# A change to a kernel

A Trainium2 kernel in Tile. Each change is traced through the code before it is run; then its result is given, and at the end why.

## The inputs

From the reference program:

~~~python
kernel_name = 'mk_cond_seq_d2_seqx_r2_c47fb6'
~~~

The reference program's inputs, by name, type and shape:

~~~text
x: float32 [32, 128, 512]
cond_1024: float32 [32, 512]
mask_BxS_bk0: bool [32, 128]
L0_cond_ada_w: float32 [512, 1536]
L0_cond_ada_b: float32 [1536]
L0_cond_ssm_w1: float32 [512, 512]
L0_cond_ssm_b1: float32 [512]
L0_cond_ssm_w2: float32 [512, 512]
L0_cond_ssm_b2: float32 [512]
L0_cond_bwd_w1: float32 [512, 512]
L0_cond_bwd_b1: float32 [512]
L0_cond_bwd_w2: float32 [512, 512]
L0_cond_bwd_b2: float32 [512]
L0_cond_ffada_w: float32 [512, 1536]
L0_cond_ffada_b: float32 [1536]
L0_cond_ff_w1: float32 [512, 1024]
L0_cond_ff_b1: float32 [1024]
L0_cond_ff_w2: float32 [1024, 512]
L0_cond_ff_b2: float32 [512]
L1_cond_ln1_w: float32 [512]
L1_cond_ln1_b: float32 [512]
L1_cond_ln2_w: float32 [512]
L1_cond_ln2_b: float32 [512]
L1_cond_wq: float32 [512, 512]
L1_cond_bq: float32 [512]
L1_cond_wk: float32 [512, 512]
L1_cond_bk: float32 [512]
L1_cond_wv: float32 [512, 512]
L1_cond_bv: float32 [512]
L1_cond_wo: float32 [512, 512]
L1_cond_bo: float32 [512]
L1_cond_wt_attn: float32 [512, 1024]
L1_cond_bt_attn: float32 [1024]
L1_cond_wt_ffn: float32 [512, 1024]
L1_cond_bt_ffn: float32 [1024]
L1_cond_w1: float32 [512, 2048]
L1_cond_b1: float32 [2048]
L1_cond_w2: float32 [2048, 512]
L1_cond_b2: float32 [512]
~~~

## The kernel

This version passes the check below. Parts that the changes do not touch are left out, as marked.

~~~python
import math
from contextlib import ExitStack
import concourse.bass as bass
import concourse.tile as tile
from concourse import mybir
from concourse.masks import make_identity
from concourse._compat import with_exitstack
F32 = mybir.dt.float32
FPR = mybir.dt.float32r
I32 = mybir.dt.int32
BF16 = mybir.dt.bfloat16
U8 = mybir.dt.uint8
U32 = mybir.dt.uint32
AF = mybir.ActivationFunctionType
ALU = mybir.AluOpType
AX = mybir.AxisListType
PSUM = bass.MemoryType.PSUM
DRAM = bass.MemoryType.DRAM
B, S, D = 32, 128, 512
NH, HD = 16, 32
EARLY = 6
LAG = 2
NOSLOT = 8192.0
@with_exitstack
def tile_kernel(ctx: ExitStack, tc: tile.TileContext, a: dict, out: bass.AP):
    nc = tc.nc
    P = 128
    cp = ctx.enter_context(tc.tile_pool(name="const", bufs=1))
    wp = ctx.enter_context(tc.tile_pool(name="w", bufs=40))
    rawp = ctx.enter_context(tc.tile_pool(name="raw", bufs=4))
    xp = ctx.enter_context(tc.tile_pool(name="x", bufs=8))
    sp = ctx.enter_context(tc.tile_pool(name="tmp", bufs=2))
    sm = ctx.enter_context(tc.tile_pool(name="small", bufs=3))
    dp = ctx.enter_context(tc.tile_pool(name="dram", bufs=1, space=DRAM))
    psy = ctx.enter_context(tc.tile_pool(name="psy", bufs=4, space=PSUM))
    psh = ctx.enter_context(tc.tile_pool(name="psh", bufs=2, space=PSUM))
    pst = ctx.enter_context(tc.tile_pool(name="pst", bufs=2, space=PSUM))
    uid = [0]
    mark = {}
    NOSYNC = mybir.DependencyInfo(mybir.DependencyClass.NoSync, mybir.DependencyReason.DATA)
    SYNC = mybir.DependencyInfo(mybir.DependencyClass.Sync, mybir.DependencyReason.DATA)
    def nm(s):
        uid[0] += 1
        return f"{s}_{uid[0]}"
    x_src = [a["x"][b] for b in range(B)]
    def load_x(src, b):
        t = xp.tile([P, D], F32, tag="x", name=nm("x"))
        nc.sync.dma_start(t, src[b])
        return t
    ident = cp.tile([P, P], F32, name="ident")
    make_identity(nc, ident)
    cond = sp.tile([P, D], F32, tag="xh", name="cond")
    nc.sync.dma_start(cond[:B, :], a["cond_1024"])
    abc = tc.alloc_tile_pool(name="abc", bufs=1, reuse_waits="tile")
    mrow = abc.tile([B, P // 4], I32, name="mrow")
    nc.scalar.dma_start(mrow, a["mask_BxS_bk0"])
    mrowf = abc.tile([B, P], F32, name="mrowf")
    nc.vector.tensor_copy(mrowf, mrow.bitcast(U8))
    ones = abc.tile([P, P], F32, name="ones")
    nc.vector.memset(ones, 1.0)
    upper = abc.tile([P, P], F32, name="upper")
    nc.gpsimd.affine_select(upper, ones, pattern=[[1, P]], compare_op=ALU.is_ge, fill=0.0, base=0,
                            channel_multiplier=-1)
    upper_s = abc.tile([B, B], F32, name="upper_s")
    nc.gpsimd.affine_select(upper_s, ones[:B, :B], pattern=[[1, B]], compare_op=ALU.is_ge, fill=0.0, base=-1,
                            channel_multiplier=-1)
    iota_i = sp.tile([P, 4, P], I32, tag="nf", name="iota_i", bufs=3)[:, 0, :]
    nc.gpsimd.iota(iota_i, pattern=[[1, P]], base=0, channel_multiplier=0)
    iota128 = abc.tile([P, P], F32, name="iota128")
    nc.vector.tensor_copy(iota128, iota_i)
    seg_i = abc.tile([P, 2, 4], I32, name="seg_i")
    nc.gpsimd.iota(seg_i, pattern=[[1, 2], [2, 4]], base=0, channel_multiplier=0)
    seg8 = abc.tile([P, 2, 4], F32, name="seg8")
    nc.vector.tensor_copy(seg8, seg_i)
    tok_i = abc.tile([P, 2, B], I32, name="tok_i")
    nc.gpsimd.iota(tok_i[:, 0, :], pattern=[[0, B]], base=0, channel_multiplier=1)
    nc.gpsimd.iota(tok_i[:, 1, :], pattern=[[1, B]], base=0, channel_multiplier=0)
    tok_sb = abc.tile([P, 2, B], BF16, name="tok_sb")
# ... lines 79 to 84 left out
    COL = {}
# ... lines 86 to 89 left out
    cols = cp.tile([P, nvec], F32, name="cols")
    def load_vecs():
        vrow = abc.tile([P, P], F32, name="vrow")
        for name, n in vec_rows:
            nc.sync.dma_start(vrow[COL[name] : COL[name] + n, :], a[name].rearrange("(n p) -> n p", p=P))
        pt = pst.tile([P, 4, P], F32, tag="t", name=nm("pt"))
        nc.tensor.transpose(pt[:, 0, :nvec], vrow[:nvec, :], ident[:nvec, :nvec])
        nc.vector.tensor_copy(cols, pt[:, 0, :nvec])
    last_row = [None]
    def row_bcast(pool, name, tag):
        t = pool.tile([P, D], F32, tag=tag, name=nm("row"), bufs=1)
        last_row[0] = nc.sync.dma_start(t, a[name].unsqueeze(0).to_broadcast([P, D]))
        return t
    mT = pst.tile([P, 4, P], F32, tag="t", name=nm("pt"))
    mTw = nc.tensor.transpose(mT[:, 0, :B], mrowf, ident[:B, :B])
    sil = sp.tile([P, D], F32, tag="xh", name="sil")
    nc.scalar.activation(sil[:B, :], cond[:B, :], AF.Silu)
    sT = cp.tile([P, 4, B], F32, name="sT")
    tT = cp.tile([P, 4, B], F32, name="tT")
    for src, dst in ((sil, sT), (cond, tT)):
        pt = pst.tile([P, 4, P], F32, tag="t", name=nm("pt"))
        for c in range(4):
            with tc.issue_after(mTw.ins):
                nc.tensor.transpose(pt[:, c, :B], src[:B, c * P : (c + 1) * P], ident[:B, :B])
        nc.vector.tensor_copy(dst, pt[:, :, :B])
    last_load = [None]
    def load_raw(src, kc, pool=None, tag="raw"):
        t = (pool or rawp).tile([P, D], F32, tag=tag, name=nm("raw"))
        last_load[0] = nc.sync.dma_start(t, src[kc * P : (kc + 1) * P, :])
        return t
    def ada_load(part, pool=None, tag="raw", wide=False):
        wn, _, _, cb = part
        src = a[wn][:, cb * D : (cb + 1) * D]
        if not wide:
            return [load_raw(src, kc, pool, tag) for kc in range(4)]
        t = pool.tile([P, 4, D], F32, tag=tag, name=nm("raw"))
        last_load[0] = nc.sync.dma_start(t, src.rearrange("(k p) n -> p k n", p=P))
        return [t[:, kc, :] for kc in range(4)]
    def ada_bias(parts):
        brow = sp.tile([P, D], F32, tag="xh", name=nm("brow"))
        for j, (wn, bn, lt, cb) in enumerate(parts):
            last_row[0] = nc.sync.dma_start(
                brow[32 * j : 32 * j + 32, :],
                a[bn][cb * D : (cb + 1) * D].unsqueeze(0).to_broadcast([32, D]),
            )
        return brow
    def ada_mm(parts, ws, steps=None, ps=None):
        if ps is None:
            ps = psy.tile([P, D], F32, tag="y", name=nm("ada"))
        for j, kc in steps or [(j, kc) for j in range(len(parts)) for kc in range(4)]:
            nc.tensor.matmul(
                ps[32 * j : 32 * j + 32, :], parts[j][2][:, kc, :], ws[j][kc],
                start=(kc == 0), stop=(kc == 3), tile_position=(0, 32 * j),
            )
        return ps
    def ada_emb(ps, brow, n, emb=None):
        if emb is None:
            emb = sp.tile([P, D], F32, tag="o", name=nm("emb"), bufs=3)
        nc.vector.tensor_tensor(emb[: 32 * n, :], ps[: 32 * n, :], brow[: 32 * n, :], ALU.add)
        return emb
    def ada_cols(emb, n):
        pt = pst.tile([P, 4, P], F32, tag="t", name=nm("pt"))
        for c in range(4):
            nc.tensor.transpose(
                pt[:, c, : 32 * n], emb[: 32 * n, c * P : (c + 1) * P], ident[: 32 * n, : 32 * n]
            )
        return pt
    def l0_cols(emb, key):
        pt = ada_cols(emb, 3)
        sc = cp.tile([P, 4, B], F32, name="sc" + key)
        sh = cp.tile([P, 4, B], F32, name="sh" + key)
        nc.vector.tensor_scalar_add(sc, pt[:, :, 0:32], 1.0)
        nc.vector.tensor_copy(sh, pt[:, :, 32:64])
        g = dp.tile([B, D], F32, name="gate" + key)
        nc.sync.dma_start(g, emb[64:96, :])
        return sc, sh, g
    L1_ADA = [
        ("L1_cond_wt_attn", "L1_cond_bt_attn", tT, 0), ("L1_cond_wt_attn", "L1_cond_bt_attn", tT, 1),
        ("L1_cond_wt_ffn", "L1_cond_bt_ffn", tT, 0), ("L1_cond_wt_ffn", "L1_cond_bt_ffn", tT, 1),
    ]
    def l1_cols(emb):
        pt = ada_cols(emb, 4)
        res = []
        for i, (wn, bn) in enumerate((("L1_cond_ln1_w", "L1_cond_ln1_b"), ("L1_cond_ln2_w", "L1_cond_ln2_b"))):
            sc1 = sm.tile([P, 4, B], F32, tag="sc1", name=nm("sc1"), bufs=2)
            nc.vector.tensor_scalar_add(sc1, pt[:, :, 64 * i + 32 : 64 * i + 64], 1.0)
            sc = cp.tile([P, 4, B], F32, name=f"scL{i}")
            sh = cp.tile([P, 4, B], F32, name=f"shL{i}")
            wcol = cols[:, COL[wn] : COL[wn] + 4].unsqueeze(2).to_broadcast([P, 4, B])
            bcol = cols[:, COL[bn] : COL[bn] + 4].unsqueeze(2).to_broadcast([P, 4, B])
            nc.vector.tensor_tensor(sc, sc1, wcol, ALU.mult)
            nc.vector.tensor_tensor(sc1, sc1, bcol, ALU.mult)
            nc.vector.tensor_tensor(sh, sc1, pt[:, :, 64 * i : 64 * i + 32], ALU.add)
            res.append((sc, sh))
        return res
    def prep(src, pool=None, tag="w", eng=None, after=None):
        pool = pool or wp
        res = []
        def gen():
            for kc in range(4):
                raw = load_raw(src, kc)
                if after is not None:
                    tc.add_manual_dep(last_load[0].ins, after.ins.name, SYNC, reason="after the gathers")
                hi = pool.tile([P, D], FPR, tag=tag, name=nm("whi"))
                lo = pool.tile([P, D], FPR, tag=tag, name=nm("wlo"))
                nc.scalar.copy(hi, raw)
                (eng or nc.vector).tensor_tensor(lo, raw, hi.bitcast(F32), ALU.subtract)
                res.append((hi, lo))
                yield
        return res, gen()
    def run(g):
        for _ in g:
            pass
    def stats_ops(xs, eps):
        n = len(xs)
        st = sm.tile([P, n, 6], F32, tag=f"st{n}", name=nm("st"))
        mv = sm.tile([P, n, 2], F32, tag=f"mv{n}", name=nm("mv"))
        v = sm.tile([P, n], F32, tag=f"v{n}", name=nm("v"))
        nmean = sm.tile([P, n], F32, tag=f"nm{n}", name=nm("nmean"))
        yi = sm.tile([P, n], I32, tag=f"yi{n}", name=nm("yi"))
        y = yi.bitcast(F32)
        w = sm.tile([P, n], F32, tag=f"nw{n}", name=nm("nw"))
        def ops():
            for i in range(n):
                yield nc.vector.bn_stats(st[:, i, :], xs[i])
                yield nc.vector.bn_aggr(mv[:, i, :], st[:, i, :])
            yield nc.vector.tensor_scalar_add(v, mv[:, :, 1], eps)
            yield nc.vector.tensor_scalar_mul(nmean, mv[:, :, 0], -1.0)
            yield nc.vector.tensor_scalar(yi, v.bitcast(I32), 1, None, ALU.logical_shift_right)
            yield nc.vector.tensor_scalar(yi, yi, -1, 0x5F3759DF, ALU.mult, ALU.add)
            for _ in range(3):
                yield nc.vector.tensor_tensor(w, y, y, ALU.mult)
                yield nc.vector.scalar_tensor_tensor(w, w, -0.5, v, ALU.mult, ALU.mult)
                yield nc.vector.scalar_tensor_tensor(y, w, 1.5, y, ALU.add, ALU.mult)
        return nmean, y, ops()
    def ln_stats(xs, eps):
        nmean, y, ops = stats_ops(xs, eps)
        run(ops)
        return nmean, y
    def in_order(*gens):
        prev = None
        for g, k in gens:
            for _ in range(k):
                i = next(g)
                if prev is not None:
                    tc.add_manual_dep(i.ins, prev.ins.name, NOSYNC, reason="an order that hides latencies")
                prev = i
    def ln(xs, b0, sc, sh, eps, nh, nl, eng=None):
        n = len(xs)
        nmean, y = ln_stats(xs, eps)
        yield
        for i in range(n):
            b = b0 + i
            xh = sp.tile([P, D], F32, tag="xh", name=nm("xh"))
            (eng or nc.gpsimd).tensor_scalar(xh, xs[i], nmean[:, i : i + 1], y[:, i : i + 1], ALU.add, ALU.mult)
            pt = pst.tile([P, 4, P], F32, tag="t", name=nm("pt"))
            for c in range(4):
                nc.tensor.transpose(pt[:, c, :], xh[:, c * P : (c + 1) * P], ident)
            nf = sp.tile([P, 4, P], F32, tag="nf", name=nm("nf"), bufs=3)
            for c in range(4):
                mark["nf"] = nc.scalar.activation(
                    nf[:, c, :], pt[:, c, :], AF.Identity, scale=sc[:, c, b : b + 1], bias=sh[:, c, b : b + 1]
                )
            tok = slice(i * P, (i + 1) * P)
            nc.vector.tensor_copy(nh[:, :, tok], nf)
            mark["nl"] = nc.vector.tensor_tensor(nl[:, :, tok], nf, nh[:, :, tok].bitcast(F32), ALU.subtract)
            yield
    def mlp_chunks(hp, TB, nh, nl, w1, gelu, bcol, parts=1):
        hs = {}
        def chunk(m, pool=psh, tag="h"):
            ph = pool.tile([P, TB], F32, tag=tag, name=nm("ph"))
            u, ms = w1(m // 4), slice((m % 4) * P, (m % 4) * P + P)
            np_ = 1 if m else parts
            for q in range(np_):
                tq = slice(q * TB // np_, (q + 1) * TB // np_)
                n = 0
                for kc in range(4):
                    whi, wlo = u[kc]
                    for l, rr in ((whi, nh), (whi, nl), (wlo, nh)):
                        nc.tensor.matmul(ph[:, tq], l[:, ms], rr[:, kc, tq], start=(n == 0), stop=(n == 11))
                        n += 1
            g = hp.tile([P, TB], F32, tag="g", name=nm("g"), bufs=2)
            mark["gelu"] = nc.scalar.activation(g, ph, gelu, bias=cols[:, bcol[m] : bcol[m] + 1])
            g2 = hp.tile([P, 2, TB], FPR, tag="g2", name=nm("g2"), bufs=4)
# ... lines 274 to 278 left out
    def mlp(TB, chunks, w2, nmc, hooks):
        nb = TB // P
        chunk, hs = chunks
        ys = [psy.tile([P, D], F32, tag="y", name=nm("y")) for _ in range(nb)]
# ... lines 283 to 301 left out
        return ys
    def store(dst, t):
        nc.sync.dma_start(dst, t)
    def colrange(name, n):
        return list(range(COL[name], COL[name] + n))
    abn = [
        tc.alloc_tile_pool(name="abn0", bufs=1, side="right", reuse_waits="tile"),
        tc.alloc_tile_pool(name="abn1", bufs=1, reuse_waits="tile"),
    ]
    abh = tc.alloc_tile_pool(name="abh", bufs=2, reuse_waits="tile")
    def new_n(pool, TB):
        return (
            pool.tile([P, 4, TB], FPR, tag="nh", name=nm("nh")),
            pool.tile([P, 4, TB], FPR, tag="nl", name=nm("nl")),
        )
    mcol = abc.tile([P, B], F32, name="mcol")
    nc.vector.tensor_copy(mcol, mT[:, 0, :B])
    rtot = sm.tile([B, 1], F32, tag="rtot", name="rtot", bufs=1)
    nc.vector.tensor_reduce(rtot, mrowf, AX.X, ALU.add)
    rtb = sp.tile([P, D], F32, tag="xh", name="rtb")[:B, :P]
    nc.vector.tensor_copy(rtb, rtot.to_broadcast([B, P]))
    pp = psh.tile([P, D], F32, tag="h", name=nm("pos"))
    nc.tensor.matmul(pp[:, :B], upper, mcol, start=True, stop=False)
    nc.tensor.matmul(pp[:, :B], rtb, upper_s, start=False, stop=True)
    pn = psh.tile([P, D], F32, tag="h", name=nm("cnt"))
    cntw = nc.tensor.matmul(pn[:, :1], rtb, ones[:B, :1], start=True, stop=True)
    cnt = abc.tile([P, 1], I32, name="cnt")
    nc.vector.tensor_copy(cnt, pn[:, :1])
    slot = abc.tile([P, B], F32, name="slot")
    nc.vector.scalar_tensor_tensor(slot, pp[:, :B], -1.0 - NOSLOT, mcol, ALU.add, ALU.mult)
    slot_i = abc.tile([P, B], I32, name="slot_i")
    nc.vector.tensor_scalar_add(slot_i, slot, NOSLOT)
    part_i = abc.tile([P, 2, B], I32, name="part_i")
    nc.vector.tensor_scalar(part_i[:, 0, :], slot_i, 63, None, ALU.bitwise_and)
    nc.vector.tensor_scalar(part_i[:, 1, :], slot_i, 6, None, ALU.logical_shift_right)
    part = abc.tile([P, 2, B], F32, name="part")
    nc.vector.tensor_copy(part, part_i)
    def token_list():
        rh = abc.tile([P, B, 2, 3, 4], BF16, tag="rh", name=nm("rh"), bufs=1)
        for h in range(2):
            rhw = nc.vector.tensor_tensor(
                rh[:, :, h, 2, :], part[:, 1, :].unsqueeze(2).to_broadcast([P, B, 4]),
                seg8[:, h, :].unsqueeze(1).to_broadcast([P, B, 4]), ALU.is_equal)
        for h in range(2):
            for k in range(2):
                nc.gpsimd.tensor_tensor(
                    rh[:, :, h, k, :], rh[:, :, h, 2, :], tok_sb[:, k, :].unsqueeze(2).to_broadcast([P, B, 4]), ALU.mult)
        pls = [psh.tile([P, D], F32, tag="h", name=nm("pl")) for _ in range(2)]
        for q in range(4):
            oh = sp.tile([P, 8, 64], BF16, tag=("nf", "o")[q // 3], name=nm("onehot"), bufs=3)
            with tc.issue_after(rhw.ins):
                nc.vector.tensor_tensor(
                    oh, iota128[:, :64].unsqueeze(1).to_broadcast([P, 8, 64]),
                    part[:, 0, 8 * q : 8 * q + 8].unsqueeze(2).to_broadcast([P, 8, 64]), ALU.is_equal)
            for k in range(8):
                b = 8 * q + k
                for h in range(2):
                    mark["pl"] = nc.tensor.matmul(
                        pls[h][64 * h : 64 * h + 64, :12], oh[:, k, :], rh[:, b, h, :, :],
                        start=(b == 0), stop=(b == B - 1), tile_position=(0, 64 * h))
        pl = sm.tile([P, 12], F32, tag="pl", name=nm("pl"), bufs=1)
        for h in range(2):
            nc.vector.tensor_copy(pl[64 * h : 64 * h + 64, :], pls[h][64 * h : 64 * h + 64, :12])
        idf = sm.tile([P, 4], F32, tag="idf", name=nm("idf"), bufs=2)
        nc.vector.scalar_tensor_tensor(idf, pl[:, 4:8], float(P), pl[:, 0:4], ALU.mult, ALU.add)
        ids = sm.tile([P, 4], I32, tag="ids", name=nm("ids"), bufs=2)
        nc.vector.tensor_copy(ids, idf)
        bidf = sm.tile([P, 4], F32, tag="bidf", name=nm("bidf"), bufs=2)
        nc.vector.tensor_copy(bidf, pl[:, 4:8])
        sf = sm.tile([P, 4], F32, tag="sf", name=nm("sf"), bufs=2)
        nc.vector.tensor_scalar(sf, pl[:, 8:12], -NOSLOT, NOSLOT, ALU.mult, ALU.add)
        nc.vector.tensor_tensor(sf, sf, idf, ALU.add)
        sids = sm.tile([P, 4], I32, tag="sids", name=nm("sids"), bufs=2)
        last = nc.vector.tensor_copy(sids, sf)
        bsel = sp.tile([P, D], F32, tag="xh", name=nm("bsel")).rearrange("p (i k) -> p i k", i=4)[:, :, :96]
        nc.vector.tensor_tensor(
            bsel.rearrange("p i (r b) -> p i r b", r=3),
            iota128[:, :B].unsqueeze(1).unsqueeze(1).to_broadcast([P, 4, 3, B]),
            bidf.unsqueeze(2).unsqueeze(2).to_broadcast([P, 4, 3, B]), ALU.is_equal)
        pt = pst.tile([P, 4, P], F32, tag="t", name=nm("pt"))
        for i in range(4):
            nc.tensor.transpose(pt[:96, i, :], bsel[:, i, :], ident)
        bT = abc.tile([96, 4, P], FPR, tag="bT", name=nm("bT"))
        bTw = nc.scalar.copy(bT, pt[:96])
        return ids.bitcast(U32), bT, sids.bitcast(U32), last, bTw
    L0_A, L0_FF = ([("L0_cond_" + w + "_w", "L0_cond_" + w + "_b", sT, j) for j in (1, 0, 2)] for w in ("ada", "ffada"))
    wsA = [ada_load(part, wp, "w") for part in L0_A]
    biasA = ada_bias(L0_A)
    with tc.issue_after(cntw.ins):
        psA = ada_mm(L0_A, wsA, [(0, 0), (0, 1)])
    embL = abc.tile([P, D], F32, name="embL")
    def after(load, ins):
        tc.add_manual_dep(load.ins, ins.ins.name, SYNC, reason="leave the DMA queues to the gathers")
    eh = abc.tile([96, D], FPR, name="eh")
    el = abc.tile([96, D], FPR, name="el")
    def gather(dst, src, idx, n):
        return nc.gpsimd.indirect_dma_start(
            out=dst, out_offset=None, in_=src, in_offset=bass.IndirectOffsetOnAxis(ap=idx, axis=0),
            bounds_check=n - 1, oob_is_err=False)
    x_flat = a["x"].rearrange("b s d -> (b s) d")
    x1 = dp.tile([B * S, D], F32, name="x1")
    def gather_x(ids):
        xs = []
        for i in range(4):
            t = xp.tile([P, D], F32, tag="x", name=nm("xg"))
            w = gather(t, x_flat, ids[:, i : i + 1], B * S)
            xs.append(t)
        return xs, w
    def emb_rows(dst, bT, i, k):
        r = slice(32 * k, 32 * k + 32)
        nc.tensor.matmul(dst, bT[r, i, :], eh[r, :], start=True, stop=False, tile_position=(32 * k, 0))
        nc.tensor.matmul(dst, bT[r, i, :], el[r, :], start=False, stop=True, tile_position=(32 * k, 0))
    def sel_norm(xs, bT, nh, nl):
        n = 4
        Es = [[], []]
        for k in range(2):
            for i in range(n):
                if k == 0:
                    E = psy.tile([P, D], F32, tag="y", name=nm("E"))
                elif i < 2:
                    E = pst.tile([P, 4, P], F32, tag="t", name=nm("E")).rearrange("p c t -> p (c t)")
                else:
                    E = psh.tile([P, D], F32, tag="h", name=nm("E"))
                emb_rows(E, bT, i, k)
                Es[k].append(E)
        (nmA, rsA, A), (nmB, rsB, Bg) = (stats_ops(xs[2 * h : 2 * h + 2], 1e-6) for h in range(2))
        nmean, rstd = ([(k[0], k[1])[i // 2][:, i % 2 : i % 2 + 1] for i in range(n)] for k in ((nmA, nmB), (rsA, rsB)))
        xhs = [sp.tile([P, D], F32, tag=("xh", "nf")[i // 2], name=nm("xh"), bufs=2 + i // 2) for i in range(n)]
        def normed():
            for i in range(n):
                yield nc.vector.scalar_tensor_tensor(xhs[i], xs[i], nmean[i], Es[0][i], ALU.add, ALU.mult)
                yield nc.vector.scalar_tensor_tensor(xhs[i], xhs[i], rstd[i], Es[1][i], ALU.mult, ALU.add)
        X = normed()
        in_order((A, 8), (Bg, 2), (A, 3), (Bg, 2), (A, 3), *((Bg, 1), (A, 1)) * 3, *((X, 1), (Bg, 2)) * 4, (Bg, 2), (X, 4))
        for i in range(n):
            xh = xhs[i]
            pt = pst.tile([P, 4, P], F32, tag="t", name=nm("pt"))
            for c in range(4):
                nc.tensor.transpose(pt[:, c, :], xh[:, c * P : (c + 1) * P], ident)
            tok = slice(i * P, (i + 1) * P)
            nc.scalar.copy(nh[:, :, tok], pt)
            last = nc.vector.tensor_tensor(nl[:, :, tok], pt, nh[:, :, tok].bitcast(F32), ALU.subtract)
        return last
    def sel_mlp(nh, nl, xs, bT, sids, hooks, opool, otag, obufs):
        Gs = []
        def gates():
            for i in range(4):
                G = abh.tile([P, D], F32, tag="G", name=nm("G"), bufs=4)
                pg = psh.tile([P, D], F32, tag="h", name=nm("pg"))
                emb_rows(pg, bT, i, 2)
                nc.scalar.copy(G, pg)
                Gs.append(G)
        def bias():
            for i in range(4):
                gr = opool.tile([P, D], F32, tag=otag, name=nm("gr"), bufs=obufs)
                nc.gpsimd.tensor_tensor(gr, Gs[i], rowA[0], ALU.mult)
                nc.gpsimd.tensor_tensor(xs[i], xs[i], gr, ALU.add)
        hooks.setdefault(1, []).append(gates)
        hooks.setdefault(4, []).append(bias)
        chunks = mlp_chunks(abh, 512, nh, nl, lambda u: wA[("ssm_w1", "bwd_w1")[u]], AF.Gelu,
                            colrange("L0_cond_ssm_b1", 4) + colrange("L0_cond_bwd_b1", 4))
        ys = mlp(512, chunks, lambda u: wA[("ssm_w2", "bwd_w2")[u]], 8, hooks)
        ws = []
        for i in range(4):
            nc.vector.tensor_tensor(ys[i], ys[i], Gs[i], ALU.mult)
            t = opool.tile([P, D], F32, tag=otag, name=nm("o"), bufs=obufs)
            nc.vector.tensor_tensor(t, ys[i], xs[i], ALU.add)
            w = nc.gpsimd.indirect_dma_start(
                out=x1[:, :], out_offset=bass.IndirectOffsetOnAxis(ap=sids[:, i : i + 1], axis=0), in_=t,
                in_offset=None, bounds_check=B * S - 1, oob_is_err=False)
            for w0 in ws:
                tc.declare_no_dep(w.ins, w0.ins, reason="the rows of different slots are different")
            ws.append(w)
        return ws
    ids0, bT0, sids0, sidw, bTw = token_list()
    with tc.issue_after(mark["pl"].ins):
        ada_mm(L0_A, wsA, [(0, 2), (0, 3)] + [(j, kc) for j in (1, 2) for kc in range(4)], psA)
    embA = ada_emb(psA, biasA, 3)
    nc.vector.tensor_scalar_add(embA[0:32, :], embA[0:32, :], 1.0)
    nc.scalar.copy(eh, embA[:96, :])
    nc.vector.tensor_tensor(el, embA[:96, :], eh.bitcast(F32), ALU.subtract)
    xs0, xg0 = gather_x(ids0)
    nA = new_n(abn[0], 512)
    def table(func, after):
        t = sm.tile([P, 4], F32, tag="warm", name=nm("warm"), bufs=1)
        with tc.issue_after(after.ins):
            return nc.scalar.activation(t, ident[:, :4], func)
    table(AF.Gelu, bTw)
    nl0 = sel_norm(xs0, bT0, *nA)
    wA = {}
    def prepA(k):
        wA[k], g = prep(a["L0_cond_" + k], eng=nc.gpsimd if k != "bwd_w1" else None,
                        after=xg0)
        with tc.issue_after(xg0.ins), tc.issue_after(nl0.ins):
            run(g)
    prepA("ssm_w1")
    prepA("ssm_w2")
    load_vecs()
    wsB = []
    for part_, tag in zip(L0_FF, ("nh", "nl")):
        with tc.issue_after(last_load[0].ins):
            wsB.append(ada_load(part_, abn[1], tag, wide=True))
            after(last_load[0], xg0)
    with tc.issue_after(last_load[0].ins):
        wsB.append(ada_load(L0_FF[2], xp, "x"))
        biasB = ada_bias(L0_FF)
    adas = {"B": l0_cols(ada_emb(ada_mm(L0_FF, wsB), biasB, 3), "B")}
    def copy_x(m):
        with tc.issue_after((last_row if m == 0 else last_load)[0].ins):
            for k in (range(4) if m == 0 else range(3 * m + 1, 3 * m + 4)):
                nc.sync.dma_start(x1[k * 256 : (k + 1) * 256, :], x_flat[k * 256 : (k + 1) * 256, :])
    x2 = [dp.tile([P, D], F32, name=f"x2_{b}") for b in range(B)]
    x3 = [dp.tile([P, D], F32, name=f"x3_{b}") for b in range(B)]
    def unitsB():
        return [a["L0_cond_ff_w1"][:, 0:512], a["L0_cond_ff_w2"][0:512, :],
                a["L0_cond_ff_w1"][:, 512:1024], a["L0_cond_ff_w2"][512:1024, :]]
    def unitsC():
        return [a["L1_cond_" + k] for k in ("wq", "wk", "wv", "wo")]
    def unitsD():
        r = []
        for u in range(4):
            r.append(a["L1_cond_w1"][:, u * 512 : (u + 1) * 512])
            r.append(a["L1_cond_w2"][u * 512 : (u + 1) * 512, :])
        return r
    wB, wC, wD = [], [], []
    uB, uC, uD = unitsB(), unitsC(), unitsD()
    def prep_into(lst, src, pool=None, tag="w", eng=None):
        def f():
            res, g = prep(src, pool, tag, eng)
            lst.append(res)
            run(g)
        return f
    def rows():
        r = row_bcast(abh, "L0_cond_ssm_b2", "rowA")
        after(last_row[0], xg0)
        r2 = row_bcast(abh, "L0_cond_bwd_b2", "rowB")
        after(last_row[0], xg0)
        with tc.issue_after(nl0.ins):
            nc.vector.tensor_tensor(r, r, r2, ALU.add)
        rowA.append(r)
    rowA = []
    hooks = {m: [lambda m=m: copy_x(m)] for m in range(1, 5)}
    copy_x(0)
    def after_gelu(f):
        def g():
            with tc.issue_after(mark["gelu"].ins):
                f()
        return g
    hooks[0] = [after_gelu(lambda: prepA("bwd_w1"))]
    hooks[1] += [after_gelu(lambda: prepA("bwd_w2")), rows]
    hooks[3].append(prep_into(wB, uB[0]))
    wsL, biasL = [], []
    def loadL():
        with tc.issue_after(last_load[0].ins):
            wsL.append(ada_load(L1_ADA[0], abn[1], "nh", wide=True))
            wsL.append(ada_load(L1_ADA[1], abn[1], "nl", wide=True))
            wsL.append(ada_load(L1_ADA[2], xp, "x"))
            wsL.append(ada_load(L1_ADA[3]))
            biasL.append(ada_bias(L1_ADA))
    hooks[4].append(loadL)
    scat = sel_mlp(*nA, xs0, bT0, sids0, hooks, sp, "o", 3)
    with tc.issue_after(mark["mm"].ins):
        ada_emb(ada_mm(L1_ADA, wsL), biasL[0], 4, embL)
    n_sel = nc.values_load(cnt[0:1, 0:1], min_val=0, max_val=B * S,
                           skip_runtime_bounds_check_because="a count of 4096 mask entries")
    with tc.For_i(512, n_sel, 512) :
        nc.vector.tensor_scalar_add(seg8, seg8, 8.0)
        idsL, bTL, sidsL, _, _ = token_list()
        xsL, _ = gather_x(idsL)
        nL = new_n(abn[0], 512)
        sel_norm(xsL, bTL, *nL)
        for w in sel_mlp(*nL, xsL, bTL, sidsL, {}, abh, "g", 2):
            for w0 in scat:
                tc.declare_no_dep(w.ins, w0.ins, reason="the rows of different slots are different")
    x_last = [None]
    def load_x1(b):
        t = xp.tile([P, D], F32, tag="x", name=nm("x"))
        x_last[0] = ld = nc.sync.dma_start(t, x1[b * P : (b + 1) * P, :])
        for w in scat:
            tc.add_manual_dep(ld.ins, w.ins.name, SYNC, reason="the rows of the selected tokens")
        return t
    xc, nC = {}, {}
    def ln2(src, i, cp_, pool, sc, sh, store_n, store_x):
        if cp_ == 0:
            store_n[i] = new_n(pool, 256)
            store_x[i] = []
        b = 2 * i + cp_
        x_t = load_x(src, b)
        store_x[i].append(x_t)
        nh, nl = store_n[i]
        tok = slice(cp_ * P, cp_ * P + P)
        run(ln([x_t], b, sc, sh, 1e-5, nh[:, :, tok], nl[:, :, tok]))
    x_cur = [load_x1(i) for i in range(4)]
    n_cur = new_n(abn[0], 512)
    for b0, b1 in ((0, 1), (1, 4)):
        run(ln(x_cur[b0:b1], b0, adas["B"][0], adas["B"][1], 1e-6, *(n[:, :, b0 * P : b1 * P] for n in n_cur), eng=nc.vector))
    ln0_last = mark["nl"]
    with tc.issue_after(x_last[0].ins):
        prep_into(wB, uB[1], eng=nc.gpsimd)()
    table(AF.Gelu_apprx_tanh, mark["nf"])
    rowB = row_bcast(abh, "L0_cond_ff_b2", "rowB")
    with tc.issue_after(last_load[0].ins):
        x_next = [load_x1(4 + i) for i in range(4)]
    for i in range(8):
        hooks = {}
        def add(m, f):
            hooks.setdefault(m, []).append(f)
        if i == 0:
            for u in (2, 3):
                add(u - 2, after_gelu(prep_into(wB, uB[u], eng=nc.gpsimd)))
        if i == 1:
            add(1, lambda: adas.__setitem__("L1", l1_cols(embL)))
        if i == 3:
            add(2, prep_into(wC, uC[0]))
        if i == 7:
            abn[0].release()
            cn = tc.alloc_tile_pool(name="cn", bufs=2, side="right", reuse_waits="tile")
            for k in range(4):
                add(4 + k, lambda k=k: ln2(x2, k // 2, k % 2, cn, *adas["L1"][0], nC, xc))
            add(4, prep_into(wC, uC[1]))
            add(4 + LAG, prep_into(wC, uC[2]))
            add(8, prep_into(wC, uC[3]))
        if i < 7:
            nn, xs = new_n(abn[(i + 1) % 2], 512), x_next
            g = ln(xs, (i + 1) * 4, adas["B"][0], adas["B"][1], 1e-6, *nn)
            def step(g=g):
                with tc.issue_after(ln0_last.ins):
                    next(g, None)
            for m in (1, 4, 5, 6, 7):
                add(m, step)
        Gs = []
        for bi in range(4):
            G = abh.tile([P, D], F32, tag="G", name=nm("G"), bufs=4)
            with tc.issue_after(x_last[0].ins):
                nc.sync.dma_start(G, adas["B"][2][i * 4 + bi : i * 4 + bi + 1, :].to_broadcast([P, D]))
            Gs.append(G)
        chunks = mlp_chunks(abh, 512, *n_cur, lambda u: wB[2 * u], AF.Gelu_apprx_tanh, colrange("L0_cond_ff_b1", 8),
                            1 if i else 2)
        ys = mlp(512, chunks, lambda u: wB[2 * u + 1], 8, hooks)
        for bi in range(4):
            t = sp.tile([P, D], F32, tag="o", name=nm("o"), bufs=3)
            nc.vector.tensor_tensor(t, ys[bi], rowB, ALU.add)
            nc.vector.tensor_tensor(t, t, Gs[bi], ALU.mult)
            nc.gpsimd.tensor_tensor(t, t, x_cur[bi], ALU.add)
            store(x2[i * 4 + bi], t)
        if i < 7:
            n_cur, x_cur = nn, xs
            if i < 6:
                x_next = [load_x1((i + 2) * 4 + k) for k in range(4)]
# ... lines 651 to 654 left out
    cqk = tc.alloc_tile_pool(name="cqk", bufs=2, reuse_waits="tile")
    cpool = tc.alloc_tile_pool(name="cpool", bufs=2, side="right", reuse_waits="tile")
# ... lines 657 to 660 left out
    SCALE = 1.0 / math.sqrt(HD)
    NB2 = B // 2
    q_, k_, v_, o_ = {}, {}, {}, {}
    def qk_half(i, h):
        if h == 0:
            q_[i] = cqk.tile([P, 4, 256], F32, tag="q", name=nm("q"))
            k_[i] = cqk.tile([P, 4, 256], F32, tag="k", name=nm("k"))
            v_[i] = []
        nh, nl = nC[i]
        for wu, bn, dst in ((wC[0], "L1_cond_bq", q_[i]), (wC[1], "L1_cond_bk", k_[i])):
            ph = psh.tile([P, 2, 256], F32, tag="h", name=nm("ph"))
# ... lines 672 to 685 left out
    def v_half(i, h):
        nh, nl = nC[i]
        ph = psh.tile([P, D], F32, tag="h", name=nm("ph"))
        tok = slice(h * P, h * P + P)
        n = 0
        for kc in range(4):
# ... lines 692 to 695 left out
        v = cpool.tile([P, D], F32, tag="v", name=nm("v"), bufs=5)
        nc.vector.tensor_tensor(v, ph, bvr, ALU.add)
        v_[i].append(v)
    def scores(i, h):
        Ss = [psy.tile([P, 4, P], F32, tag="y", name=nm("S")) for _ in range(4)]
# ... lines 701 to 709 left out
        p = cpool.tile([P, 4, 4, P], F32, tag="p", name=nm("p"), bufs=2)
        mx = sm.tile([P, 4, 4], F32, tag="mx", name=nm("mx"))
        ss = sm.tile([P, 4, 4], F32, tag="ss", name=nm("ss"))
# ... lines 713 to 722 left out
    def av(i, h, p):
        if h == 0:
            o_[i] = (cpool.tile([P, 4, 256], FPR, tag="oh", name=nm("oh"), bufs=1),
                     cpool.tile([P, 4, 256], FPR, tag="ol", name=nm("ol"), bufs=1))
        oh, ol = o_[i]
        pa = psh.tile([P, 4, P], F32, tag="h", name=nm("pa"))
        for cc in range(2):
            for b in range(2):
                cb = cc * 2 + b
                pt = pst.tile([P, 4, P], F32, tag="t", name=nm("pt"))
                for j in range(4):
                    nc.tensor.transpose(pt[:, j, :], p[:, j, cb, :], ident)
                pT = sp.tile([P, 4, P], F32, tag="nf", name=nm("pT"), bufs=3)
# ... lines 736 to 748 left out
    def oproj(i):
        oh, ol = o_.pop(i)
        for b in range(2):
            tok = slice(b * P, b * P + P)
            ph = psh.tile([P, D], F32, tag="h", name=nm("ph"))
# ... lines 754 to 759 left out
            t = sp.tile([P, D], F32, tag="o", name=nm("o"), bufs=3)
# ... lines 761 to 795 left out
    dn = tc.alloc_tile_pool(name="dpool", bufs=2, reuse_waits="tile")
    def chunksD(i):
        return mlp_chunks(dn, 256, *nD[i], lambda u: wD[2 * u], AF.Gelu, colrange("L1_cond_b1", 16))
# ... lines 799 to 808 left out
    for u in range(5, 8):
        pool = tc.alloc_tile_pool(name=f"wx{u}", bufs=8, reuse_waits="tile")
        wx.append(pool)
        prep_into(wD, uD[u], pool, "w")()
    for i in range(NB2):
        hooks = {}
# ... lines 815 to 818 left out
        for bi in range(2):
            t = sp.tile([P, D], F32, tag="o", name=nm("o"), bufs=3)
# ... lines 821 to 827 left out
_INS = [
# ... lines 829 to 837 left out
def kernel(**inputs):
# ... lines 839 to 843 left out
    for name in _INS:
# ... lines 845 to 848 left out
        args[name] = nc.dram_tensor(
            f"in_{name}_dram", v.shape, mybir.dt.from_np(v.dtype), kind="ExternalInput"
        ).ap()
    out = nc.dram_tensor("out_0_dram", (B, S, D), F32, kind="ExternalOutput").ap()
# ... lines 853 to 857 left out
~~~

## The check

Each version is built for the chip and then run in the instruction-level simulator with its race detector on. The run must end, and the outputs must be finite and agree with the reference within bounds. A version can fail by a data race, a semaphore race, a deadlock, NaN or inf, wrong values, a read of memory that it has not written, or a refusal by the build. The simulator fills memory that was never written with NaN and refuses most reads of bytes that still belong to an earlier tile. Tile gives a tile its slot at its first write; tiles of one tag take their slots in the order in which the code first writes them, while other ready work may be reordered; a deadlock over slots is found when the kernel is built.

## Change 1, to the kernel above

~~~diff
--- before.py
+++ after.py
@@ -20,6 +20,7 @@
 NH, HD = 16, 32
 EARLY = 6
 LAG = 2
+LOADL = 6
 NOSLOT = 8192.0
 @with_exitstack
 def tile_kernel(ctx: ExitStack, tc: tile.TileContext, a: dict, out: bass.AP):
@@ -135,8 +136,8 @@
         return brow
     def ada_mm(parts, ws, steps=None, ps=None):
         if ps is None:
-            ps = psy.tile([P, D], F32, tag="y", name=nm("ada"))
-        for j, kc in steps or [(j, kc) for j in range(len(parts)) for kc in range(4)]:
+            ps = psh.tile([P, D], F32, tag="h", name=nm("ada"))
+        for j, kc in steps or [(j, kc) for kc in range(4) for j in range(len(parts))]:
             nc.tensor.matmul(
                 ps[32 * j : 32 * j + 32, :], parts[j][2][:, kc, :], ws[j][kc],
                 start=(kc == 0), stop=(kc == 3), tile_position=(0, 32 * j),
@@ -226,8 +227,7 @@
         nmean, y, ops = stats_ops(xs, eps)
         run(ops)
         return nmean, y
-    def in_order(*gens):
-        prev = None
+    def in_order(*gens, prev=None):
         for g, k in gens:
             for _ in range(k):
                 i = next(g)
@@ -346,7 +346,7 @@
             for k in range(2):
                 nc.gpsimd.tensor_tensor(
                     rh[:, :, h, k, :], rh[:, :, h, 2, :], tok_sb[:, k, :].unsqueeze(2).to_broadcast([P, B, 4]), ALU.mult)
-        pls = [psh.tile([P, D], F32, tag="h", name=nm("pl")) for _ in range(2)]
+        pl = psh.tile([P, D], F32, tag="h", name=nm("pl"))
         for q in range(4):
             oh = sp.tile([P, 8, 64], BF16, tag=("nf", "o")[q // 3], name=nm("onehot"), bufs=3)
             with tc.issue_after(rhw.ins):
@@ -357,13 +357,11 @@
                 b = 8 * q + k
                 for h in range(2):
                     mark["pl"] = nc.tensor.matmul(
-                        pls[h][64 * h : 64 * h + 64, :12], oh[:, k, :], rh[:, b, h, :, :],
+                        pl[64 * h : 64 * h + 64, :12], oh[:, k, :], rh[:, b, h, :, :],
                         start=(b == 0), stop=(b == B - 1), tile_position=(0, 64 * h))
-        pl = sm.tile([P, 12], F32, tag="pl", name=nm("pl"), bufs=1)
-        for h in range(2):
-            nc.vector.tensor_copy(pl[64 * h : 64 * h + 64, :], pls[h][64 * h : 64 * h + 64, :12])
         idf = sm.tile([P, 4], F32, tag="idf", name=nm("idf"), bufs=2)
-        nc.vector.scalar_tensor_tensor(idf, pl[:, 4:8], float(P), pl[:, 0:4], ALU.mult, ALU.add)
+        nc.vector.tensor_scalar_mul(idf, pl[:, 4:8], float(P))
+        nc.vector.tensor_tensor(idf, pl[:, 0:4], idf, ALU.add)
         ids = sm.tile([P, 4], I32, tag="ids", name=nm("ids"), bufs=2)
         nc.vector.tensor_copy(ids, idf)
         bidf = sm.tile([P, 4], F32, tag="bidf", name=nm("bidf"), bufs=2)
@@ -373,27 +371,32 @@
         nc.vector.tensor_tensor(sf, sf, idf, ALU.add)
         sids = sm.tile([P, 4], I32, tag="sids", name=nm("sids"), bufs=2)
         last = nc.vector.tensor_copy(sids, sf)
-        bsel = sp.tile([P, D], F32, tag="xh", name=nm("bsel")).rearrange("p (i k) -> p i k", i=4)[:, :, :96]
+        bsel = sp.tile([P, D], F32, tag="xh", name=nm("bsel")).rearrange("p (i k) -> p i k", i=4)
         nc.vector.tensor_tensor(
-            bsel.rearrange("p i (r b) -> p i r b", r=3),
-            iota128[:, :B].unsqueeze(1).unsqueeze(1).to_broadcast([P, 4, 3, B]),
-            bidf.unsqueeze(2).unsqueeze(2).to_broadcast([P, 4, 3, B]), ALU.is_equal)
+            bsel.rearrange("p i (r b) -> p i r b", r=4),
+            iota128[:, :B].unsqueeze(1).unsqueeze(1).to_broadcast([P, 4, 4, B]),
+            bidf.unsqueeze(2).unsqueeze(2).to_broadcast([P, 4, 4, B]), ALU.is_equal)
         pt = pst.tile([P, 4, P], F32, tag="t", name=nm("pt"))
         for i in range(4):
-            nc.tensor.transpose(pt[:96, i, :], bsel[:, i, :], ident)
-        bT = abc.tile([96, 4, P], FPR, tag="bT", name=nm("bT"))
-        bTw = nc.scalar.copy(bT, pt[:96])
+            nc.tensor.transpose(pt[:, i, :], bsel[:, i, :], ident)
+        bT = abc.tile([P, 4, P], FPR, tag="bT", name=nm("bT"))
+        bTw = nc.scalar.copy(bT, pt)
         return ids.bitcast(U32), bT, sids.bitcast(U32), last, bTw
     L0_A, L0_FF = ([("L0_cond_" + w + "_w", "L0_cond_" + w + "_b", sT, j) for j in (1, 0, 2)] for w in ("ada", "ffada"))
-    wsA = [ada_load(part, wp, "w") for part in L0_A]
+    wsA = [[], [], []]
+    for kc in range(4):
+        for ws, (wn, _, _, cb) in zip(wsA, L0_A):
+            ws.append(load_raw(a[wn][:, cb * D : (cb + 1) * D], kc, wp, "w"))
+    L0_A, wsA = ([v[j] for j in (0, 0, 1, 2)] for v in (L0_A, wsA))
     biasA = ada_bias(L0_A)
+    stepsA = [(j, kc) for kc in range(4) for j in range(4)]
     with tc.issue_after(cntw.ins):
-        psA = ada_mm(L0_A, wsA, [(0, 0), (0, 1)])
+        psA = ada_mm(L0_A, wsA, stepsA[:4], psy.tile([P, D], F32, tag="y", name=nm("ada")))
     embL = abc.tile([P, D], F32, name="embL")
     def after(load, ins):
         tc.add_manual_dep(load.ins, ins.ins.name, SYNC, reason="leave the DMA queues to the gathers")
-    eh = abc.tile([96, D], FPR, name="eh")
-    el = abc.tile([96, D], FPR, name="el")
+    eh = abc.tile([P, D], FPR, name="eh")
+    el = abc.tile([P, D], FPR, name="el")
     def gather(dst, src, idx, n):
         return nc.gpsimd.indirect_dma_start(
             out=dst, out_offset=None, in_=src, in_offset=bass.IndirectOffsetOnAxis(ap=idx, axis=0),
@@ -408,14 +411,16 @@
             xs.append(t)
         return xs, w
     def emb_rows(dst, bT, i, k):
-        r = slice(32 * k, 32 * k + 32)
-        nc.tensor.matmul(dst, bT[r, i, :], eh[r, :], start=True, stop=False, tile_position=(32 * k, 0))
-        nc.tensor.matmul(dst, bT[r, i, :], el[r, :], start=False, stop=True, tile_position=(32 * k, 0))
-    def sel_norm(xs, bT, nh, nl):
+        if k == 0:
+            return nc.tensor.matmul(dst, bT[:64, i, :], eh[:64, :], start=True, stop=True, tile_position=(0, 0))
+        r = slice(32 * k + 32, 32 * k + 64)
+        nc.tensor.matmul(dst, bT[r, i, :], eh[r, :], start=True, stop=False, tile_position=(r.start, 0))
+        nc.tensor.matmul(dst, bT[r, i, :], el[r, :], start=False, stop=True, tile_position=(r.start, 0))
+    def sel_norm(xs, bT, nh, nl, prev=None):
         n = 4
         Es = [[], []]
-        for k in range(2):
-            for i in range(n):
+        for i in range(n):
+            for k in range(2):
                 if k == 0:
                     E = psy.tile([P, D], F32, tag="y", name=nm("E"))
                 elif i < 2:
@@ -432,7 +437,8 @@
                 yield nc.vector.scalar_tensor_tensor(xhs[i], xs[i], nmean[i], Es[0][i], ALU.add, ALU.mult)
                 yield nc.vector.scalar_tensor_tensor(xhs[i], xhs[i], rstd[i], Es[1][i], ALU.mult, ALU.add)
         X = normed()
-        in_order((A, 8), (Bg, 2), (A, 3), (Bg, 2), (A, 3), *((Bg, 1), (A, 1)) * 3, *((X, 1), (Bg, 2)) * 4, (Bg, 2), (X, 4))
+        in_order((A, 8), (Bg, 2), (A, 3), (Bg, 2), (A, 3), *((Bg, 1), (A, 1)) * 3, *((X, 1), (Bg, 2)) * 4, (Bg, 2), (X, 4),
+                 prev=prev)
         for i in range(n):
             xh = xhs[i]
             pt = pst.tile([P, 4, P], F32, tag="t", name=nm("pt"))
@@ -475,11 +481,12 @@
         return ws
     ids0, bT0, sids0, sidw, bTw = token_list()
     with tc.issue_after(mark["pl"].ins):
-        ada_mm(L0_A, wsA, [(0, 2), (0, 3)] + [(j, kc) for j in (1, 2) for kc in range(4)], psA)
-    embA = ada_emb(psA, biasA, 3)
-    nc.vector.tensor_scalar_add(embA[0:32, :], embA[0:32, :], 1.0)
-    nc.scalar.copy(eh, embA[:96, :])
-    nc.vector.tensor_tensor(el, embA[:96, :], eh.bitcast(F32), ALU.subtract)
+        ada_mm(L0_A, wsA, stepsA[4:], psA)
+    embA = ada_emb(psA, biasA, 4)
+    nc.vector.tensor_scalar_add(embA[:64, :], embA[:64, :], 1.0)
+    nc.scalar.copy(eh, embA)
+    nc.vector.tensor_tensor(eh[32:64, :], embA[32:64, :], eh[32:64, :].bitcast(F32), ALU.subtract)
+    elw = nc.vector.tensor_tensor(el[64:, :], embA[64:, :], eh[64:, :].bitcast(F32), ALU.subtract)
     xs0, xg0 = gather_x(ids0)
     nA = new_n(abn[0], 512)
     def table(func, after):
@@ -487,7 +494,7 @@
         with tc.issue_after(after.ins):
             return nc.scalar.activation(t, ident[:, :4], func)
     table(AF.Gelu, bTw)
-    nl0 = sel_norm(xs0, bT0, *nA)
+    nl0 = sel_norm(xs0, bT0, *nA, elw)
     wA = {}
     def prepA(k):
         wA[k], g = prep(a["L0_cond_" + k], eng=nc.gpsimd if k != "bwd_w1" else None,
@@ -497,17 +504,15 @@
     prepA("ssm_w1")
     prepA("ssm_w2")
     load_vecs()
-    wsB = []
-    for part_, tag in zip(L0_FF, ("nh", "nl")):
+    wsB, biasB, adas = [], [], {}
+    def loadB():
         with tc.issue_after(last_load[0].ins):
-            wsB.append(ada_load(part_, abn[1], tag, wide=True))
-            after(last_load[0], xg0)
-    with tc.issue_after(last_load[0].ins):
-        wsB.append(ada_load(L0_FF[2], xp, "x"))
-        biasB = ada_bias(L0_FF)
-    adas = {"B": l0_cols(ada_emb(ada_mm(L0_FF, wsB), biasB, 3), "B")}
+            wsB.append(ada_load(L0_FF[0], abn[1], "nh", wide=True))
+            wsB.append(ada_load(L0_FF[1], abn[1], "nl", wide=True))
+            wsB.append(ada_load(L0_FF[2], xp, "x"))
+            biasB.append(ada_bias(L0_FF))
     def copy_x(m):
-        with tc.issue_after((last_row if m == 0 else last_load)[0].ins):
+        with tc.issue_after(last_load[0].ins):
             for k in (range(4) if m == 0 else range(3 * m + 1, 3 * m + 4)):
                 nc.sync.dma_start(x1[k * 256 : (k + 1) * 256, :], x_flat[k * 256 : (k + 1) * 256, :])
     x2 = [dp.tile([P, D], F32, name=f"x2_{b}") for b in range(B)]
@@ -553,15 +558,17 @@
     wsL, biasL = [], []
     def loadL():
         with tc.issue_after(last_load[0].ins):
-            wsL.append(ada_load(L1_ADA[0], abn[1], "nh", wide=True))
-            wsL.append(ada_load(L1_ADA[1], abn[1], "nl", wide=True))
-            wsL.append(ada_load(L1_ADA[2], xp, "x"))
-            wsL.append(ada_load(L1_ADA[3]))
+            for part_ in L1_ADA:
+                wsL.append(ada_load(part_, wp, "w"))
             biasL.append(ada_bias(L1_ADA))
-    hooks[4].append(loadL)
+    hooks[2].append(loadB)
+    hooks.setdefault(LOADL, []).append(loadL)
     scat = sel_mlp(*nA, xs0, bT0, sids0, hooks, sp, "o", 3)
     with tc.issue_after(mark["mm"].ins):
-        ada_emb(ada_mm(L1_ADA, wsL), biasL[0], 4, embL)
+        embB = ada_emb(ada_mm(L0_FF, wsB), biasB[0], 3)
+        psL = ada_mm(L1_ADA, wsL)
+    adas["B"] = l0_cols(embB, "B")
+    ada_emb(psL, biasL[0], 4, embL)
     n_sel = nc.values_load(cnt[0:1, 0:1], min_val=0, max_val=B * S,
                            skip_runtime_bounds_check_because="a count of 4096 mask entries")
     with tc.For_i(512, n_sel, 512) :
~~~

### Trace

1. Hunks in order.
 - `LOADL = 6` is a new constant.
 - `ada_mm`: default PSUM tile moves from `psy` tag "y" to `psh` tag "h"; default step order becomes kc outer, j inner.
 - `in_order`: takes `prev` as a keyword.
 - `token_list`: one PSUM tile `pl` in place of two plus an SBUF copy; `idf` is made in two instructions; `bsel`, `pt`, `bT` widen from 96 to 128.
 - `wsA`: 12 raw loads in kc order into `wp` tag "w"; parts become `(0, 0, 1, 2)`; `eh`, `el` widen to 128 partitions.
 - `emb_rows`, `sel_norm`: 64-row matmul for k=0, rows 64.. and 96.. for k=1, 2; E order swapped; `prev` passed.
 - `embA`, `eh`, `el`: writes over new quadrants.
 - `loadB` replaces the early FF loads and runs as a hook at 2.
 - `copy_x` now always follows `last_load`.
 - `loadL`: four parts into `wp` tag "w", hook at `LOADL`; both ada products follow the first `sel_mlp`, before the loop.

2. `ada_mm` with kc outer: does one part's `start` clear another's partial sum? Part j writes `ps[32 * j : 32 * j + 32, :]`, one quadrant each. The Trainium skill's PSUM page gives the cleared region as the bank times the quadrants written, so starts at kc=0 on quadrants 0, 1, 2, 3 touch only their own. For `psA`, `stepsA[:4]` is kc=0 for j=0..3 and `stepsA[4:]` is kc=1..3, so every quadrant gets four products with one start. Closed by the row slice.

3. `pl` as one bank: h=0 writes partitions 0..63, h=1 writes 64..127, each with `start=(b == 0)` on its own two quadrants. The twelve columns of all 128 partitions are written before `pl[:, 4:8]` is read. `tensor_scalar_mul(idf, pl[:, 4:8], ...)` has one PSUM input and `tensor_tensor(idf, pl[:, 0:4], idf, ...)` has one PSUM and one SBUF input, which stays within one PSUM tensor per VectorE instruction. Values are 128 times batch plus position, as before. Legal and equal.

4. `bsel` widened: `rearrange("p (i k) -> p i k", i=4)` gives k=128, split r=4, b=32; all 512 columns are written by the `is_equal`. The transpose fills `pt[:, i, :]` whole, and `bT` copies it whole. Rows 32r..32r+31 repeat the one-hot for r=0..3, so quadrants line up with `eh`.

5. `eh`/`el`. Quadrants 0 and 1 of `embA` both hold part 0 and its bias, since `ada_bias(L0_A)` runs after L0_A is expanded. Both get +1. `eh` takes the rounded value of all 128; then `eh[32:64]` becomes the residual `embA[32:64] - eh[32:64]`. For k=0 `bT[:64, i, :]` against `eh[:64, :]` sums hi of quadrant 0 and lo of quadrant 1, which is the former pair in one product. For k=1, `r` is 64..95 (shift); for k=2, 96..127 (gate); `elw` writes `el[64:, :]`. Is `el[:64]` ever read? No line reads it; k=0 uses only `eh`. All reads have a writer.

6. E tiles: `psy` gives four for k=0, `pst` two for i<2, `psh` two for i=2, 3. The counts equal bufs 4, 2, 2; only the order within the loop changes. At that point `psA` has been read by `ada_emb` and `pl` by its consumers, so those slots come back. `prev=elw` adds a same-engine edge to an earlier-written instruction, and `elw` needs nothing, slots included, from the chain behind it, so no cycle arises.

7. `loadB` at hook 2: `abn[1]` tags "nh" and "nl" are otherwise first used at i=0 of the FF part, later than the product with `wsB`. `wsB[2]` takes four tiles of `xp` "x": 4 for `xs0` plus 4 makes 8 = bufs. `biasB` and `biasL` take two "xh" slots, both held until after the mlp; `xhs` and earlier tiles of that tag are finished by then. bufs is 2, so this fits.

8. `loadL` now uses `ada_load(part_, wp, "w")`. Without `wide`, that is four `load_raw(src, kc, pool, tag)` per part, each `pool.tile([P, D], F32, tag="w")`: 4 x 4 = 16 tiles of `wp`, whose bufs is 40. Are there 16 slots at that time?

9. Count tag "w" in order of first writes. `wsA`: 12. `prepA("ssm_w1")`: four kc, hi and lo, 8 tiles, total 20. `prepA("ssm_w2")`: 28. Hook 0 `bwd_w1`: 36. Hook 1 `bwd_w2`: 44, needing 4 slots back; `wsA`'s last reader is `ada_mm(L0_A, wsA, stepsA[4:], psA)`, before `sel_norm`, so all 12 come back. Hook 3 `prep_into(wB, uB[0])`: 52, needing all 12. Live then: 32 of `wA` plus 8 of `wB` = 40, the pool exactly full. Hook 6 `loadL`: tiles 53 to 68, needing 16 slots from those 40.

10. When do the 40 release? `wB[0]` is read by `lambda u: wB[2 * u]` in the FF part, after the loop. The 32 tiles of `wA` are read by the first `sel_mlp`, but also by `sel_mlp(*nL, xsL, bTL, sidsL, {}, abh, "g", 2)` inside `tc.For_i(512, n_sel, 512)`, whose lambdas are `wA[("ssm_w1", "bwd_w1")[u]]` and `wA[("ssm_w2", "bwd_w2")[u]]`. In `mlp_chunks`, `w1(m // 4)` with m up to 7 reaches both first-layer units; the second-layer calls sit in the left-out part of `mlp`. The first-layer units alone hold 16 slots through the loop, and `bwd_w1` cannot be given up earlier. A release depends on all accessors of the tile, so none of these comes before the loop.

11. Could the second-layer units free 16 slots early? Only if `mlp` did not read `w2` in the loop, though the same `mlp` is called with eight chunks and both units; a loop call without them would compute no output. So they too are held.

12. Can the new tiles be delayed past the loop? `psL = ada_mm(L1_ADA, wsL)` and `ada_emb(psL, biasL[0], 4, embL)` are written ahead of the `For_i`, and the loads themselves are hooks of the earlier `sel_mlp`. The loop cannot be entered with them outstanding: its `pl` takes a slot of `psh` tag "h" after `psL`, whose first write reads the first of the loads. So the loads need slots that only the loop's end gives, and the loop follows the loads. The former version drew these tiles from `abn[1]`, `xp` and `rawp`, so this demand on "w" is new.

13. Forecast: arithmetic, bank and quadrant changes hold up; the slot cycle on `wp` tag "w" (40 held, 16 more wanted before the loop) is certain on any schedule, since first writes of a tag keep code order. The build should find it as a deadlock before anything runs.

Verdict before the run: it deadlocks (chance of passing: 4 in 100).

### Result

The version deadlocked.

~~~text
DeadlockException: Deadlock detected!
Tile raw_177_907 (needed by I-908, InstDMACopy from kernel.py::119) is waiting for a slot of tag 'w' of pool 'w' (bufs=40); all of that tag's slots are held by whi_103_604, whi_106_610, whi_109_616, whi_112_622, whi_118_649, whi_121_655, whi_124_661, whi_127_667, whi_153_780, whi_156_786, whi_159_792, whi_162_798, whi_71_452, whi_74_458, whi_77_464, whi_80_470, whi_83_476, whi_86_482, whi_89_488, whi_92_494, wlo_104_605, wlo_107_611, wlo_110_617, wlo_113_623, wlo_119_650, wlo_122_656, wlo_125_662, wlo_128_668, wlo_154_781, wlo_157_787, wlo_160_793, wlo_163_799, wlo_72_453, wlo_75_459, wlo_78_4 [cut]
If the tiles on a line above must be live at the same time, raise bufs= for their tag or give some of them another tag.
  line 860, in kernel: with tile.TileContext(nc, schedule_with_timeline_sim=True) as tc:
~~~

## Trying a fix

Steps 8 to 12 found this fault: `raw_177_907` at I-908 is `loadL`'s first tile, and 'w' (bufs=40) is full of `whi`/`wlo` tiles, the list being cut. A repair must take `loadL` off 'w'; `abn[1]`, `xp` and `rawp` come free before the loop.

~~~diff
--- before.py
+++ after.py
@@ -559,6 +559,8 @@
     def loadL():
         with tc.issue_after(last_load[0].ins):
-            for part_ in L1_ADA:
-                wsL.append(ada_load(part_, wp, "w"))
+            wsL.append(ada_load(L1_ADA[0], abn[1], "nh", wide=True))
+            wsL.append(ada_load(L1_ADA[1], abn[1], "nl", wide=True))
+            wsL.append(ada_load(L1_ADA[2], xp, "x"))
+            wsL.append(ada_load(L1_ADA[3]))
             biasL.append(ada_bias(L1_ADA))
     hooks[2].append(loadB)
~~~

Tag "w" then needs no slot beyond its 40 before the loop. The new risk is sharing with `loadB`: `abn[1]` has one slot per tag, so hook 6 waits for `ada_mm(L0_FF, wsB)`, written later. That product needs `wsB`, `sT` and the first MLP, none of which needs `wsL`, so no cycle closes. `xp` frees four slots from `xs0` or `wsB[2]`, `rawp` four after `wB[0]`'s split. A second fault hidden by the build error remains possible. Chance of passing: 77 in 100.

The patched version passed the check.

The run confirms that taking `loadL` off tag "w" ends the deadlock and that the shared `abn[1]` slots close no new cycle; no run tested another hunk alone, and the patched version was not run on a chip. The patch cures the fault. It gives up the change's placement of these parts in `wp`: the two `abn[1]` loads now wait for the product with `wsB`. The "must" of the try is too strict: the message also names a larger `bufs=` for the tag, which no run tried. Calling `loadL` later but still ahead of the loop, with its tiles left on tag "w", would not help, because the loop body still needs the 32 tiles of `wA`.

## Why change 1 failed

The rule: a tile's slot comes free only after every accessor of that tile, and for a tile written before a dynamic loop, accessors inside the loop count until the loop ends. A tile that must be consumed before the loop therefore cannot take a slot that the loop still holds. Before the change these loads drew on other tags, whose earlier tiles have their last readers ahead of the loop.

On a chip. The build stops while the instructions are being ordered, so no program exists and nothing reaches a chip.

The trace in hindsight. The forecast was right, and by the real cause. Steps 9, 10 and 12 decided it, and they hold.

Step 11 rested on `mlp`, whose lines are partly left out, when it inferred that the second-layer units are held; the message agrees, since its five groups of `whi` holders include those of all four `wA` units. The closures of steps 2 to 7 on arithmetic, banks and slots were not settled by the first result, since the build stopped first. The patched version keeps the lines that those steps cover and passes, which supports them together; no run tested one of them alone. Step 7's sharing of `abn[1]` is closer there, because `loadL` takes both tags again after `loadB`.

To carry over. When loads move to another pool tag ahead of a dynamic loop, count the tag's live tiles at that point, holding every tile that the loop body or later code still reads, and compare with `bufs`.
